# A change to a kernel

A Trainium2 kernel in raw Bass. Each change is traced through the code before it is run; then its result is given, and at the end why.

## The inputs

From the reference program:

~~~python
kernel_name = 'mk_recurrent_d1_jaxref_r8_2f67fb'
~~~

The reference program's inputs, by name, type and shape:

~~~text
L0_attn_x: float32 [4, 512, 128]
L0_attn_W_dkv: float32 [128, 32]
L0_attn_W_uk: float32 [32, 512]
L0_attn_W_uv: float32 [32, 512]
L0_attn_W_dq: float32 [128, 64]
L0_attn_W_uq: float32 [64, 512]
L0_attn_W_qr: float32 [64, 256]
L0_attn_W_kr: float32 [128, 32]
L0_attn_W_out: float32 [512, 128]
L0_attn_idx_wq: float32 [128, 256]
L0_attn_idx_wk: float32 [128, 64]
L0_attn_idx_w: float32 [4]
L0_attn_raw_delta: float32 [16]
L0_ffn_wqkv: float32 [2, 128, 1536]
L0_ffn_q_scale: float32 [2, 64]
L0_ffn_k_scale: float32 [2, 64]
L0_ffn_wo: float32 [2, 512, 128]
L0_ffn_ln_g: float32 [2, 128]
L0_ffn_ln_b: float32 [2, 128]
L0_ffn_w1: float32 [2, 128, 682]
L0_ffn_b1: float32 [2, 682]
L0_ffn_w2: float32 [2, 341, 128]
L0_ffn_b2: float32 [2, 128]
~~~

## The kernel

This version passes the check below. Parts that the changes do not touch are left out, as marked.

~~~python
from contextlib import ExitStack
import numpy as np
import concourse.bass as bass
from concourse import mybir
B, L, D = 4, 512, 128
P = 128
TILES = L // P
WIN = 64
NW_T = P // WIN
CKV, CQ, ROPE, HALF = 32, 64, 32, 16
HEADS, DH = 8, 64
IDX_HEADS = 4
TOPK = 96
FAR = TOPK - WIN
LAYERS = 2
INNER = HEADS * DH
HID = 341
HCH = [(0, 128), (128, 128), (256, HID - 256)]
PAIRS = HEADS // 2
SLOTS = 2 * WIN
SCALE = float((DH + ROPE) ** -0.5)
# ... lines 22 to 28 stand in the diff
    def add(self, name, width):
        self.at[name] = (self.n, self.n + width)
# ... lines 31 to 42 stand in the diff
        r.add(name, width)
    w = Columns()
    for name, width in (("dkv4", 128), ("dq", CQ), ("kr4", 128), ("kr4p", 128), ("idxq", IDX_HEADS * DH),
                        ("idxk2", 128), ("qr", 256), ("qrp", 256), ("qkv", LAYERS * 3 * INNER),
                        ("rot", LAYERS * 2 * INNER), ("wo", LAYERS * 4 * D), ("w1", LAYERS * 2 * HID),
                        ("w2", LAYERS * 3 * D), ("qks", LAYERS * 4), ("lng", LAYERS), ("lnb", LAYERS),
                        ("b1a", LAYERS * 3), ("b1g", LAYERS * 3), ("b2", LAYERS), ("idxw", IDX_HEADS),
# ... lines 50 to 52 left out
    for name, width in (("uqT", HEADS * CQ), ("ukT", HEADS * CKV), ("uvT", HEADS * CKV), ("out", HEADS * D)):
        s.add(name, width)
    return c, r, w, s
def constants():
    c, r, _, _ = layout()
    a = np.zeros((P, c.n), np.float32)
    def put(name, v):
# ... lines 60 to 66 stand in the diff
    half = np.arange(0, DH, 2, dtype=np.float32)
    inv = (1.0 / np.float32(10000.0) ** (half / np.float32(DH))).astype(np.float32)
    fr = (t[:, None] * inv[None, :]).astype(np.float32).astype(np.float64)
    fr = np.concatenate([fr, fr], 1)
    base = (half.astype(np.float64) + 0.4 * DH) / (1.4 * DH)
    power = (t.astype(np.float64) - L // 2) / float(WIN // 2)
# ... lines 73 to 75 left out
    for name, f in (("cos_q", np.cos(fr) * sc * 8.0), ("sin_q", np.sin(fr) * sc * 8.0 * sg),
                    ("cos_k", np.cos(fr) / sc), ("sin_k", np.sin(fr) / sc * sg)):
        put(name, np.tile(f.T, (2, 1)))
# ... lines 79 to 93 left out
    put("mask_a0", np.where(np.where(first, s >= WIN, al), 0.0, NEG))
    put("far_mask", np.where(p[None, :] <= p[:, None], 0.0, NEG))
    j = np.arange(FAR)[None, :]
    keep = j < (p[:, None] - (WIN - 1))
    put("keep0", keep)
    put("fill0", np.where(keep, 0, WIN + j))
# ... lines 100 to 107 stand in the diff
    rc = np.zeros((32, FAR, 32))
    rs = np.zeros((32, FAR, 32))
    for i in range(HALF):
        lo, hi = i, i + HALF
        rc[lo, :, lo] = rc[hi, :, hi] = np.cos(ang[:, i])
        rs[lo, :, lo] = rs[hi, :, hi] = -np.sin(ang[:, i])
# ... lines 114 to 118 left out
class Region:
    def __init__(self, full):
        self.full, self.jobs, self.read = full, {}, None
    def start(self, pe, job, read, count):
        assert job not in self.jobs, job
        self.jobs[job] = len(self.jobs) + 1
# ... lines 125 to 130 stand in the diff
    def __init__(self, sem):
        self.x_loaded = sem("x_loaded")
        self.dve_step = sem("dve_step")
# ... lines 134 to 136 left out
        self.xn_ready = sem("xn_ready")
        self.xnT_ready = sem("xnT_ready")
# ... lines 139 to 157 stand in the diff
        self.pT_ready = sem("pT_ready")
        self.o_ready = sem("o_ready")
# ... lines 160 to 163 left out
        self.rstdh_ready = sem("rstdh_ready")
        self.hn_ready = sem("hn_ready")
# ... lines 166 to 217 left out
def project(nc, b, k, scope):
    F, U32 = mybir.dt.float32, mybir.dt.uint32
    ALU, ACT, AX = mybir.AluOpType, mybir.ActivationFunctionType, mybir.AxisListType
# ... lines 221 to 253 stand in the diff
            mm = nc.tensor.matmul
            rZ.start(pe, "xnT", a.xnT_ready, 1)
            pe.wait_ge(a.xn_ready, TILES)
            for i in range(TILES):
# ... lines 258 to 291 stand in the diff
                    at = WIN + i * P - WIN * (1 - par)
                    last = mm(k.Z[:, par, :], hT[:, at:at + P], W("qkv", l * 3 * INNER + 2 * INNER, INNER),
                              start=True, stop=True)
                last.then_inc(rZ.full, 1)
# ... lines 296 to 315 stand in the diff
                pe.wait_ge(a.pT_ready, TILES * l + i + 1)
# ... lines 317 to 323 stand in the diff
                pe.wait_ge(a.hT_ready, 2 * l + 1)
                for n in range(8):
# ... lines 326 to 339 stand in the diff
                pe.wait_ge(a.o_ready, TILES * (l + 1))
                for c in range(PAIRS):
                    last = mm(k.Ub, W("wo", (l * PAIRS + c) * D, D), oT[:, c, :], start=(c == 0), stop=(c == PAIRS - 1))
                last.then_inc(rU.full, 1)
                rX.start(pe, f"mean{l}", a.hc_ready, l + 1)
                pe.wait_ge(a.hT_ready, 2 * l + 2)
                mm(k.X[:, 0, :], C("mean_ones"), hT[:, WIN:], start=True, stop=True).then_inc(rX.full, 1)
                rY.start(pe, f"var{l}", a.lnh_ready, l + 1)
                pe.wait_ge(a.sqh_ready, l + 1)
                mm(k.Y[:, 0, :], C("mean_ones"), sq[:, 0, :], start=True, stop=True).then_inc(rY.full, 1)
                pe.wait_ge(a.hng_ready, l + 1)
                for j, (off, n) in enumerate(HCH):
# ... lines 352 to 354 left out
                    mm(reg[0:n, 1, :], W("w1", l * 2 * HID + off, n), hng[:, :], start=True, stop=True).then_inc(r.full, 1)
# ... lines 356 to 359 left out
                last.then_inc(rU.full, 1)
        @block.sync
        def _(sp):
            sp.dma_start(k.x_in[:, :, :], k.x_d[bass.ds(b, 1), :, :].rearrange("a (i p) d -> p (a i) d", p=P)).then_inc(a.x_loaded, 16)
            sp.wait_ge(a.far_idx_ready, 1)
            for g in range(GR):
                sp.dma_start(k.scratch.rearrange("r (i g t) -> g r i t", g=GR, t=32)[g],
                             k.idx_h[32 * g:32 * g + 32, :, :]).then_inc(a.far_idx_stored, 16)
# ... lines 368 to 380 stand in the diff
        def _(act):
            op = nc.scalar.activation
            act.wait_ge(a.var_ready, 1)
            op(lnv[:, :], mv[:, :, 1], ACT.Ln, bias=C("eps")).then_inc(a.lnv_ready, 1)
            act.wait_ge(a.lnv_ready, 1)
# ... lines 386 to 418 stand in the diff
                    act.wait_ge(a.o_ready, TILES * l + i - 1)
# ... lines 420 to 449 stand in the diff
                    reg, r = pair(j)
                    act.wait_ge(r.full, r.nth(f"up{l}.{j}"))
                    if j >= 2:
                        act.wait_ge(a.hid_ready, 3 * l + j - 1)
                    op(gl[0:n, j % 2, :], reg[0:n, 0, :], ACT.Gelu, bias=W("b1g", 3 * l + j, 1, rows=n)).then_inc(a.gelu_ready, 1)
# ... lines 455 to 457 left out
        def _(dve):
            ve = nc.vector
            step = [0]
            def link(ins):
                step[0] += 1
# ... lines 463 to 469 stand in the diff
            for i in range(TILES):
                link(ve.bn_stats(stats[:, i, :], k.x_in[:, i, :]))
                ins = ve.bn_aggr(mv[:, i, :], stats[:, i, :])
            ins.then_inc(a.var_ready, 1)
            dve.wait_ge(a.rstd_ready, 1)
# ... lines 475 to 503 stand in the diff
                    link(ve.tensor_tensor(idx_f[:, :], idx_f[:, :], C("fill0"), ALU.add))
                link(ve.transpose(idx_t[:, :], idx_f[:, :]))
# ... lines 506 to 538 stand in the diff
            def copy_o(l, i):
# ... lines 540 to 563 stand in the diff
                dve.wait_ge(a.x1_ready, l + 1)
# ... lines 565 to 572 stand in the diff
                    dve.wait_ge(a.gelu_ready, 3 * l + j + 1)
                    ve.scalar_tensor_tensor(hid[0:n, j, :], reg[0:n, 1, :], W("b1a", 3 * l + j, 1, rows=n),
                                            gl[0:n, j % 2, :], ALU.add, ALU.mult).then_inc(a.hid_ready, 1)
                dve.wait_ge(rU.full, rU.nth(f"down{l}"))
                ve.scalar_tensor_tensor(x2[:, 1:], k.Ub, W("b2", l, 1), x1[:, 1:], ALU.add, ALU.add).then_inc(a.x2_ready, 1)
                dve.wait_ge(a.x2_ready, l + 1)
                x, off = x2, 1
def latents(nc, b, k, scope):
    F, BF = mybir.dt.float32, mybir.dt.bfloat16
    ALU, ACT = mybir.AluOpType, mybir.ActivationFunctionType
    a, C, W = k.sems, k.C, k.W
    def sb(name, shape, dt=F):
        return k.sb(name, shape, dt, scope)
# ... lines 586 to 592 left out
    rX, rY, rZ, rW = Region(a.x_full), Region(a.y_full), Region(a.z_full), Region(a.w_full)
    rU = Region(a.u_full)
    SOFT = ("kr", "qr0", "qr1")
    def tile(i):
        return slice(i * P, (i + 1) * P)
# ... lines 598 to 603 left out
    jobs = [(k.ckvS[:, :, 1, :], [k.CX[:, :, 32 * q:32 * q + 32] for q in range(3)], "r i d")]
# ... lines 605 to 614 left out
    with nc.Block() as block:
        @block.tensor
        def _(pe):
            mm = nc.tensor.matmul
            xnT = k.xnT[:, WIN:]
            rX.start(pe, "kr", a.soft_ready, 1)
            mm(k.X[:, 0, :], W("kr4"), xnT, start=True, stop=True)
            mm(k.X[:, 1, :], W("kr4p"), xnT, start=True, stop=True).then_inc(rX.full, 1)
            rZ.start(pe, "ckv", a.cq_ready, 1)
            mm(k.Z[0:CQ, 1, :], W("dq"), xnT, start=True, stop=True)
            mm(k.Z[:, 0, :], W("dkv4"), xnT, start=True, stop=True).then_inc(rZ.full, 1)
            rW.start(pe, "ckvs", a.ckvs_ready, 1)
            for i in range(TILES):
                for w in range(NW_T):
                    at = i * P + WIN * w
                    last = mm(k.Wb[:, (NW_T * i + w) * 32:(NW_T * i + w + 1) * 32], k.xnT[:, at:at + P],
                              W("dkv4", 0, CKV), start=True, stop=True)
            last.then_inc(rW.full, 1)
            pe.wait_ge(a.cq_ready, 1)
            for c in range(2):
# ... lines 635 to 637 left out
                mm(reg[:, 1, :], W("qrp", c * P, P, rows=CQ), cqT[:, :], start=True, stop=True).then_inc(r.full, 1)
            rU.start(pe, "qc0", a.qc_ready, 1)
            mm(k.Ub, k.m1[:, 0:P], cqT[:, :], start=True, stop=True).then_inc(rU.full, 1)
            rU.start(pe, "qc1", a.qc_ready, 2)
            mm(k.Ub, k.m1[:, P:2 * P], cqT[:, :], start=True, stop=True).then_inc(rU.full, 1)
# ... lines 643 to 651 left out
        def _(act):
            op = nc.scalar.activation
            def softplus_log(n):
                reg, r = soft_region(n)
                act.wait_ge(r.full, r.nth(SOFT[n]))
# ... lines 657 to 660 left out
                op(mag[:, :, :], mag[:, :, :], ACT.Exp, scale=-1.0).then_inc(a.expn_ready, 1)
                act.wait_ge(a.expn_ready, n + 1)
                op(mag[:, :, :], mag[:, :, :], ACT.Ln, bias=1.0).then_inc(a.log_ready, 1)
            def hi(s):
                if s == 0:
                    act.wait_ge(a.ckvs_ready, 1)
                elif s <= TILES:
                    reg, r = rank_region(s - 1)
                    act.wait_ge(r.full, r.nth(f"xr{s - 1}"))
# ... lines 670 to 673 left out
                op(jobs[s][1][0], jobs[s][0], ACT.Copy).then_inc(a.hi_ready, 1)
            def mid(s):
                act.wait_ge(a.rest_ready, s + 1)
                op(jobs[s][1][1], rest_of(s), ACT.Copy).then_inc(a.mid_ready, 1)
            softplus_log(0)
            act.wait_ge(rZ.full, rZ.nth("ckv"))
# ... lines 680 to 683 left out
            op(cqT[:, :], k.Z[0:CQ, 1, :], ACT.Copy).then_inc(a.cq_ready, 1)
            softplus_log(1)
            softplus_log(2)
            for c in range(2):
                act.wait_ge(rU.full, rU.nth(f"qc{c}"))
                op(k.qcT[:, c, :], k.Ub, ACT.Copy).then_inc(a.qc_ready, 1)
# ... lines 690 to 695 left out
        def _(pool):
            tt = nc.gpsimd.tensor_tensor
            for c in range(2):
                pool.wait_ge(a.soft_ready, c + 2)
                tt(pprod[:, 0, :], soft[:, c + 1, 0, :], C("tab_b_c"), ALU.mult).then_inc(a.pool_prod, 1)
                tt(pprod[:, 1, :], soft[:, c + 1, 1, :], C("tab_b_s"), ALU.mult).then_inc(a.pool_prod, 1)
                pool.wait_ge(a.pool_prod, 2 * c + 2)
                tt(k.qrB[:, c, :], pprod[:, 0, :], pprod[:, 1, :], ALU.add).then_inc(a.qb_ready, 1)
                pool.wait_ge(a.qb_ready, c + 1)
        @block.vector
        def _(dve):
            ve = nc.vector
            step = [0]
            def link(ins):
                step[0] += 1
                ins.then_inc(a.l_step, 1)
                dve.wait_ge(a.l_step, step[0])
            def softplus(n):
                reg, r = soft_region(n)
                dve.wait_ge(a.log_ready, n + 1)
                ve.scalar_tensor_tensor(soft[:, n, :, :], reg, 0.0, mag[:, :, :], ALU.max,
                                        ALU.add).then_inc(a.soft_ready, 1)
                dve.wait_ge(a.soft_ready, n + 1)
            def rotate(dst, n, done):
                link(ve.tensor_tensor(prod[:, 0, :], soft[:, n, 0, :], C("tab_a_c"), ALU.mult))
                link(ve.tensor_tensor(prod[:, 1, :], soft[:, n, 1, :], C("tab_a_s"), ALU.mult))
                ve.tensor_tensor(dst, prod[:, 0, :], prod[:, 1, :], ALU.add).then_inc(done, 1)
            def take_hi(s):
# ... lines 724 to 726 left out
                ve.tensor_tensor(rest_of(s), jobs[s][0], jobs[s][1][0], ALU.subtract).then_inc(a.rest_ready, 1)
            def lo(s):
                dve.wait_ge(a.mid_ready, s + 1)
                ve.tensor_tensor(jobs[s][1][2], rest_of(s), jobs[s][1][1], ALU.subtract).then_inc(a.lo_ready, 1)
# ... lines 731 to 738 left out
            dve.wait_ge(rW.full, rW.nth("ckvs"))
            ve.tensor_copy(k.ckvS[:, :, :, :], k.Wb[:, 0:TILES * NW_T * 32].rearrange("p (i w d) -> p i w d", w=NW_T, d=32)).then_inc(a.ckvs_ready, 1)
# ... lines 741 to 753 left out
        def _(sp):
            sp.wait_ge(a.lo_ready, len(jobs))
# ... lines 756 to 760 left out
def attend(nc, b, k, scope):
    F, BF, FH = mybir.dt.float32, mybir.dt.bfloat16, mybir.dt.float16
    ALU, ACT, AX = mybir.AluOpType, mybir.ActivationFunctionType, mybir.AxisListType
    a, C, W = k.sems, k.C, k.W
    def sb(name, shape, dt=F):
        return k.sb(name, shape, dt, scope)
# ... lines 767 to 777 left out
    nmax, bias = sb("jmax", [P, HEADS]), sb("jbias", [P, HEADS])
    rsum, rrec = sb("jsum", [P, HEADS]), sb("jrec", [P, HEADS])
# ... lines 780 to 783 left out
    rX, rY, rZ, rW = Region(a.x_full), Region(a.y_full), Region(a.z_full), Region(a.w_full)
    O2 = k.PS[:, 6:8, :]
    def tile(i):
        return slice(i * P, (i + 1) * P)
    def quad_region(o):
        return (k.Y, rY) if o % 2 == 0 else (k.Z, rZ)
    with nc.Block() as block:
        @block.tensor
        def _(pe):
            mm = nc.tensor.matmul
            def fetch(n):
# ... lines 795 to 801 left out
                last.then_inc(rZ.full, 1)
# ... lines 803 to 807 left out
                last.then_inc(rY.full, 1)
            def local_scores(i):
                rX.start(pe, f"ls{i}", a.lmasked, i + 1)
                for h in range(HEADS):
                    c, s0 = h // 4, (h % 4) * P
                    for w in range(NW_T):
                        t0 = i * P + w * WIN
# ... lines 815 to 835 left out
                    last = nc.tensor.transpose(k.X[:, h // 4, (h % 4) * P:(h % 4 + 1) * P], SC[:, i % 2, h, 0:SLOTS], C("ident"))
                last.then_inc(rX.full, 1)
            def weigh(i):
# ... lines 839 to 851 left out
                last.then_inc(rW.full, 1)
            def project_out(i):
# ... lines 854 to 862 left out
                nc.tensor.transpose(k.X[:, 1, 0:P], fT[:, :], C("ident")).then_inc(rX.full, 1)
# ... lines 864 to 905 left out
        def _(pool):
            for i in range(TILES):
                pool.wait_ge(a.jrecip_ready, i + 1)
                nc.gpsimd.tensor_tensor(SC[:, i % 2, :, :], SC[:, i % 2, :, :],
                                        rrec[:, :].unsqueeze(2).broadcast_to([P, HEADS, J]), ALU.mult).then_inc(a.jnormed, 1)
        @block.scalar
        def _(act):
            op = nc.scalar.activation
            def keep_content(n):
                q = n % QTR
                act.wait_ge(rZ.full, rZ.nth(f"gc{n}"))
# ... lines 917 to 920 left out
            for i in range(TILES):
# ... lines 922 to 929 left out
                for h in range(HEADS):
                    last = op(SC[:, i % 2, h, :], SC[:, i % 2, h, :], ACT.Exp, bias=bias[:, h:h + 1], scale=SCALE,
                              accum_out=rsum[:, h:h + 1])
# ... lines 933 to 945 left out
            def link(ins):
                step[0] += 1
                ins.then_inc(a.d_step, 1)
                dve.wait_ge(a.d_step, step[0])
# ... lines 950 to 1013 left out
def build(nc, x_d, const_d, rot_d, weights_d, setup_d, scratch, q_scratch, out_d):
    F, BF, FH, U32 = mybir.dt.float32, mybir.dt.bfloat16, mybir.dt.float16, mybir.dt.uint32
    ALU, ACT, AX = mybir.AluOpType, mybir.ActivationFunctionType, mybir.AxisListType
    cc, rr, ww, ss = layout()
    top = ExitStack()
    with top:
        def sb(name, shape, dt=F, ctx=top):
            return ctx.enter_context(nc.sbuf_tensor(name, shape, dt))
        def sem(name):
            return top.enter_context(nc.semaphore(name))
# ... lines 1024 to 1026 left out
        istack = sb("istack_bf", [96, 32], BF)
# ... lines 1028 to 1030 left out
        xnT = sb("xnT", [P, WIN + L])
        gate = sb("gate", [P, L])
        idx_h = sb("idx_h", [P, TILES, 32], FH)
        def C(name, rows=P):
            return consts[0:rows, cc.at[name][0]:cc.at[name][1]]
        def W(name, lo=0, width=None, r0=0, rows=P):
            s = ww.at[name][0] + lo
            return wts[r0:r0 + rows, s:(ww.at[name][1] if width is None else s + width)]
        PS = top.enter_context(nc.psum_tensor("PS", [P, 8, 512], F))
        X, Y, Z, Wb, Ub = PS[:, 0:2, :], PS[:, 2:4, :], PS[:, 4:6, :], PS[:, 6, :], PS[:, 7, :]
        loaded, setup_pe, setup_act, setup_dve = (sem(n) for n in ("loaded", "setup_pe", "setup_act", "setup_dve"))
        with ExitStack() as scope:
# ... lines 1043 to 1046 left out
            def S(name, lo, width):
                s = ss.at[name][0] + lo
                return setw[0:64, s:s + width]
            with nc.Block() as block:
# ... lines 1051 to 1066 left out
                def _(act):
# ... lines 1068 to 1070 left out
                    nc.scalar.activation(sig[:, 1:2], sig[:, 0:1], ACT.Sin, bias=C("negpi"),
                                         scale=float(2 * np.pi)).then_inc(setup_act, 1)
# ... lines 1073 to 1076 left out
                    def link(ins):
                        n[0] += 1
                        ins.then_inc(setup_dve, 1)
                        dve.wait_ge(setup_dve, n[0])
                    dve.wait_ge(loaded, 64)
                    link(nc.vector.memset(xnT[:, 0:WIN], 0.0))
                    link(nc.vector.tensor_copy(istack[:, :], C("istack", 96)))
# ... lines 1084 to 1103 left out
        k.sb, k.C, k.W, k.PS, k.X, k.Y, k.Z, k.Wb, k.Ub = sb, C, W, PS, X, Y, Z, Wb, Ub
        k.x_in, k.xnT, k.gate, k.idx_h, k.istack, k.m1, k.mo, k.rot_tab = x_in, xnT, gate, idx_h, istack, m1, mo, rot_tab
# ... lines 1106 to 1134 left out
def kernel(**inputs):
# ... lines 1136 to 1140 left out
    _, _, ww, ss = layout()
# ... lines 1142 to 1152 left out
    qks = np.stack([np.concatenate([s, s]) for l in range(LAYERS)
# ... lines 1154 to 1187 left out
~~~

## The check

Each version is built for the chip and then run in the instruction-level simulator with its race detector on. The run must end, and the outputs must be finite and agree with the reference within bounds. A version can fail by a data race, a semaphore race, a deadlock, NaN or inf, wrong values, a read of memory that it has not written, or a refusal by the build. The simulator fills memory that was never written with NaN and refuses most reads of bytes that still belong to an earlier tile.

## Change 1, to the kernel above

~~~diff
--- before.py
+++ after.py
@@ -22,7 +22,6 @@
 NEG = -1.0e30
 RB = 8
 GR = P // 32
-LN_SHIFT = 24
 class Columns:
     def __init__(self):
         self.at, self.n = {}, 0
@@ -31,12 +30,12 @@
         self.n += width
 def layout():
     c = Columns()
-    for name, width in (("ident", P), ("pair_ones", P), ("mean_ones", P), ("istack", 32),
+    for name, width in (("ident", P), ("pair_ones", 2), ("mean_ones", P), ("istack", 32),
                         ("cos_q", L), ("sin_q", L), ("cos_k", L), ("sin_k", L),
                         ("tab_a_c", L), ("tab_a_s", L), ("tab_b_c", L), ("tab_b_s", L),
                         ("mask_f0", P), ("mask_f", P), ("mask_a0", P), ("mask_a", P), ("far_mask", P),
                         ("keep0", FAR), ("fill0", FAR), ("iota", TILES), ("sgn", 1), ("eps", 1),
-                        ("tiny", 1), ("shift", 1), ("negpi", 1)):
+                        ("negpi", 1)):
         c.add(name, width)
     r = Columns()
     for name, width in (("rot_c", FAR * 32), ("rot_s", FAR * 32)):
@@ -60,7 +59,7 @@
         a[:, c.at[name][0]:c.at[name][1]] = v
     p = np.arange(P)
     put("ident", np.eye(P))
-    put("pair_ones", (p[:, None] // DH == p[None, :] // DH))
+    put("pair_ones", (p[:, None] // DH == np.arange(2)[None, :]))
     put("mean_ones", 1.0 / D)
     put("istack", (p[:, None] % 32 == np.arange(32)[None, :]) & (p[:, None] < 96))
     t = np.arange(L, dtype=np.float32)
@@ -100,8 +99,6 @@
     put("iota", p[:, None] + P * np.arange(TILES)[None, :])
     put("sgn", sgn[:, None])
     put("eps", 1e-5)
-    put("tiny", 2.0 ** -62)
-    put("shift", 0.5 * LN_SHIFT * np.log(2.0))
     put("negpi", -np.pi)
     rot = np.zeros((32, r.n), np.float32)
     ang = (WIN + np.arange(FAR))[:, None] * theta[None, :]
@@ -125,6 +122,8 @@
         if self.read:
             pe.wait_ge(*self.read)
         self.read = (read, count)
+    def more(self, job):
+        self.jobs[job] = len(self.jobs) + 1
     def nth(self, job):
         return self.jobs[job]
 class Signals:
@@ -139,19 +138,20 @@
         self.qi_ready = sem("qi_ready")
         self.ki_ready = sem("ki_ready")
         self.relu_ready = sem("relu_ready")
-        self.relu_used = sem("relu_used")
         self.far_idx_ready = sem("far_idx_ready")
         self.far_idx_stored = sem("far_idx_stored")
         self.hT_ready = sem("hT_ready")
         self.sq_ready = sem("sq_ready")
-        self.ln_ready = sem("ln_ready")
+        self.root_ready = sem("root_ready")
         self.rn_ready = sem("rn_ready")
+        self.zeroed = sem("zeroed")
         self.parts_ready = sem("parts_ready")
         self.ab_ready = sem("ab_ready")
-        self.qk_ready = sem("qk_ready")
+        self.k_ready = sem("k_ready")
         self.v_ready = sem("v_ready")
         self.masked_ready = sem("masked_ready")
         self.max_ready = sem("max_ready")
+        self.nbias_ready = sem("nbias_ready")
         self.prob_ready = sem("prob_ready")
         self.recip_ready = sem("recip_ready")
         self.prob_normed = sem("prob_normed")
@@ -221,33 +221,37 @@
     a, C, W = k.sems, k.C, k.W
     def sb(name, shape, dt=F):
         return k.sb(name, shape, dt, scope)
-    xn = sb("xn", [P, TILES, D])
+    def far_width(i):
+        return WIN + P * i
+    far_at = [sum(far_width(j) for j in range(i)) for i in range(TILES + 1)]
     stats, mv, lnv, rstd = sb("stats", [P, TILES, 6]), sb("mv", [P, TILES, 2]), sb("lnv", [P, TILES]), sb("rstd", [P, TILES])
-    qiT, kiT = sb("qiT", [P, 2, L]), sb("kiT", [P, L])
-    relu = sb("relu", [P, 2, 2, L])
-    score, best = sb("score", [P, L]), sb("best", [P, FAR])
+    qiT, kiZ = sb("qiT", [P, 2, L]), sb("kiZ", [P, 2, L])
+    relu = sb("relu", [P, 2, 2, far_at[TILES]])
+    score, best = sb("score", [P, 2, L]), sb("best", [P, FAR])
     idx_u, idx_f, idx_t = sb("idx_u", [P, FAR], U32), sb("idx_f", [P, FAR]), sb("idx_t", [P, FAR])
     hT = sb("hT", [P, WIN + L])
-    sq, lnr, rn = sb("sq", [P, 2, L]), sb("lnr", [P, L]), sb("rn", [P, 2, L])
-    pa, pb, ab = sb("pa", [P, 2, L]), sb("pb", [P, 2, L]), sb("ab", [P, 2, L])
-    qT, kT = sb("qT", [P, PAIRS, L]), sb("kT", [P, PAIRS, WIN + L])
+    sq, lnr, rn = sb("sq", [P, 2, L]), sb("lnr", [P, L]), sb("rn", [P, L])
+    root, rnorm = sb("root", [P, 2, PAIRS, TILES, 2]), sb("rnorm", [P, 2, PAIRS, TILES, 2])
+    pa, pb = sb("pa", [P, 2, L]), sb("pb", [P, 2, L])
+    ab, qT, kZ = sb("ab", [P, PAIRS, L]), sb("qT", [P, PAIRS, L]), sb("kZ", [P, PAIRS, 2, WIN + L])
     v = sb("v", [P, NW_T, TILES, INNER])
-    S = sb("S", [P, 2, HEADS, SLOTS])
-    nmax, rsum, rrec = sb("nmax", [P, 2, HEADS]), sb("rsum", [P, 2, HEADS]), sb("rrec", [P, 2, HEADS])
+    S = sb("S", [P, TILES, HEADS, SLOTS])
+    nmax, nbias = sb("nmax", [P, 2, HEADS]), sb("nbias", [P, 2, HEADS])
+    rsum, rrec = sb("rsum", [P, 2, HEADS]), sb("rrec", [P, 2, HEADS])
     pT, oT = sb("pT", [P, 2, HEADS, P]), sb("oT", [P, PAIRS, L])
     x1, x2 = sb("x1", [P, 1 + L]), sb("x2", [P, 1 + L])
-    hc, hn, hng = sb("hc", [P, L]), sb("hn", [P, L]), sb("hng", [P, L])
-    gl, hid = sb("gl", [P, 2, L]), sb("hid", [P, 3, L])
+    xn = pT[:, 0, 0:TILES, :]
+    spare = S[:, :, :, :].rearrange("p i h s -> p (i h s)").rearrange("p (n t) -> p n t", t=L)
+    hc, hn, hng, gl, hid = spare[:, 0, :], spare[:, 1, :], spare[:, 2, :], spare[:, 3:5, :], spare[:, 5:8, :]
     rX, rY, rZ = Region(a.x_full), Region(a.y_full), Region(a.z_full)
     rW, rU = Region(a.w_full), Region(a.u_full)
     def pair(n):
         return (k.X, rX) if n % 2 == 0 else (k.Y, rY)
-    def place(h):
-        return (h % 2) * PAIRS + h // 2
-    def far_width(i):
-        return WIN + P * i
+    def half(par):
+        return slice(DH * par, DH * par + DH)
     def tile(i):
         return slice(i * P, (i + 1) * P)
+    K, Q = 0, 1
     with nc.Block() as block:
         @block.tensor
         def _(pe):
@@ -258,34 +262,47 @@
                 last = nc.tensor.transpose(k.Z[:, 0, tile(i)], xn[:, i, :], C("ident"))
             last.then_inc(rZ.full, 1)
             pe.wait_ge(a.xnT_ready, 1)
+            rY.start(pe, "ki", a.ki_ready, 1)
+            mm(k.Y[:, 0, :], W("idxk2"), k.xnT[:, WIN:], start=True, stop=True).then_inc(rY.full, 1)
             rX.start(pe, "qi", a.qi_ready, 1)
             for c in range(2):
                 last = mm(k.X[:, c, :], W("idxq", c * P, P), k.xnT[:, WIN:], start=True, stop=True)
             last.then_inc(rX.full, 1)
-            rY.start(pe, "ki", a.ki_ready, 1)
-            mm(k.Y[:, 0, :], W("idxk2"), k.xnT[:, WIN:], start=True, stop=True).then_inc(rY.full, 1)
+            pe.wait_ge(a.zeroed, 1)
+            pe.wait_ge(a.ki_ready, 1)
             pe.wait_ge(a.qi_ready, 1)
-            pe.wait_ge(a.ki_ready, 1)
             for i in range(TILES):
                 for hp in range(2):
                     reg, r = pair(hp)
                     r.start(pe, f"idx{i}.{hp}", a.relu_ready, 2 * i + hp + 1)
                     for j in range(2):
-                        last = mm(reg[:, j, 0:far_width(i)], qiT[64 * j:64 * j + 64, hp, tile(i)],
-                                  kiT[64 * j:64 * j + 64, 0:far_width(i)], start=True, stop=True)
+                        last = mm(reg[:, j, 0:far_width(i)], qiT[:, hp, tile(i)], kiZ[:, j, 0:far_width(i)],
+                                  start=True, stop=True)
                     last.then_inc(r.full, 1)
             def qk(l, n):
-                c, which = n // 2, n % 2
+                c, which = n % PAIRS, 1 - n // PAIRS
                 reg, r = pair(n)
                 r.start(pe, f"qk{l}.{n}", a.parts_ready, 8 * l + n + 1)
                 mm(reg[:, 0, :], W("qkv", l * 3 * INNER + which * INNER + c * P, P), hT[:, WIN:], start=True, stop=True)
                 mm(reg[:, 1, :], W("rot", l * 2 * INNER + which * INNER + c * P, P), hT[:, WIN:],
                    start=True, stop=True).then_inc(r.full, 1)
             def square_sums(l, n):
-                reg, r = (k.Wb, rW) if n % 2 == 0 else (k.Ub, rU)
-                r.start(pe, f"ss{l}.{n}", a.ln_ready, 8 * l + n + 1)
+                if n == 0:
+                    rU.start(pe, f"ss{l}.{n}", a.root_ready, 2 * l + 2)
+                else:
+                    rU.more(f"ss{l}.{n}")
                 pe.wait_ge(a.sq_ready, 8 * l + n + 1)
-                mm(reg, C("pair_ones"), sq[:, n % 2, :], start=True, stop=True).then_inc(r.full, 1)
+                for i in range(TILES):
+                    at = (n * TILES + i) * 2
+                    last = mm(k.Ub[:, at:at + 2], sq[:, n % 2, tile(i)], C("pair_ones"), start=True, stop=True)
+                last.then_inc(rU.full, 1)
+            def spread_k(l, c):
+                rW.start(pe, f"rk{l}.{c}", a.k_ready, PAIRS * l + c + 1)
+                pe.wait_ge(a.rn_ready, 2 * l + 1)
+                for i in range(TILES):
+                    last = mm(k.Wb[:, tile(i)], rnorm[:, K, c, i, :].unsqueeze(2).broadcast_to([P, 2, DH]), C("ident"),
+                              start=True, stop=True)
+                last.then_inc(rW.full, 1)
             def values(l, i):
                 rZ.start(pe, f"v{l}.{i}", a.v_ready, TILES * l + i + 1)
                 for par in range(2):
@@ -296,20 +313,17 @@
             def scores(l, i):
                 reg, r = pair(i)
                 r.start(pe, f"s{l}.{i}", a.masked_ready, TILES * l + i + 1)
-                pe.wait_ge(a.qk_ready, 8 * l + 8)
                 for h in range(HEADS):
-                    r0, c = 64 * (h % 2), h // 2
                     for w in range(NW_T):
                         t0 = i * P + w * WIN
-                        last = mm(reg[64 * w:64 * w + 64, h % 2, c * P:(c + 1) * P],
-                                  qT[r0:r0 + 64, c, t0:t0 + WIN], kT[r0:r0 + 64, c, t0:t0 + SLOTS],
-                                  start=True, stop=True)
+                        last = mm(reg[64 * w:64 * w + 64, h // 4, (h % 4) * P:(h % 4 + 1) * P],
+                                  qT[:, h // 2, t0:t0 + WIN], kZ[:, h // 2, h % 2, t0:t0 + SLOTS], start=True, stop=True)
                 last.then_inc(r.full, 1)
             def prob_T(l, i):
                 rZ.start(pe, f"t{l}.{i}", a.pT_ready, TILES * l + i + 1)
                 pe.wait_ge(a.prob_normed, TILES * l + i + 1)
-                for u in range(HEADS):
-                    last = nc.tensor.transpose(k.Z[:, u // 4, (u % 4) * P:(u % 4 + 1) * P], S[:, i % 2, u, :], C("ident"))
+                for h in range(HEADS):
+                    last = nc.tensor.transpose(k.Z[:, h // 4, (h % 4) * P:(h % 4 + 1) * P], S[:, i, h, :], C("ident"))
                 last.then_inc(rZ.full, 1)
             def weigh_values(l, i):
                 rW.start(pe, f"o{l}.{i}", a.o_ready, TILES * l + i + 1)
@@ -317,7 +331,7 @@
                 for h in range(HEADS):
                     for w in range(NW_T):
                         last = mm(k.Wb[64 * (h % 2):64 * (h % 2) + 64, (h // 2) * P + w * WIN:(h // 2) * P + (w + 1) * WIN],
-                                  v[:, w, i, h * DH:(h + 1) * DH], pT[:, i % 2, place(h), w * WIN:(w + 1) * WIN],
+                                  v[:, w, i, h * DH:(h + 1) * DH], pT[:, i % 2, h, w * WIN:(w + 1) * WIN],
                                   start=True, stop=True)
                 last.then_inc(rW.full, 1)
             for l in range(LAYERS):
@@ -326,14 +340,23 @@
                     qk(l, n)
                     if n:
                         square_sums(l, n - 1)
-                    if n % 2:
-                        values(l, n // 2)
+                    if n > PAIRS:
+                        spread_k(l, n - PAIRS - 1)
                 square_sums(l, 7)
-                pe.wait_ge(a.v_ready, TILES * (l + 1))
+                spread_k(l, PAIRS - 1)
+                values(l, 0)
+                pe.wait_ge(a.ab_ready, 8 * l + 8)
+                pe.wait_ge(a.k_ready, PAIRS * (l + 1))
                 scores(l, 0)
-                for i in range(TILES):
-                    if i + 1 < TILES:
-                        scores(l, i + 1)
+                scores(l, 1)
+                values(l, 1)
+                scores(l, 2)
+                values(l, 2)
+                scores(l, 3)
+                prob_T(l, 0)
+                values(l, 3)
+                weigh_values(l, 0)
+                for i in range(1, TILES):
                     prob_T(l, i)
                     weigh_values(l, i)
                 rU.start(pe, f"wo{l}", a.x1_ready, l + 1)
@@ -368,13 +391,20 @@
             sp.wait_ge(a.far_idx_stored, 16 * GR)
         @block.gpsimd
         def _(pool):
+            for par in range(2):
+                nc.gpsimd.memset(kiZ[half(1 - par), par, :], 0.0)
+            for par in range(2):
+                nc.gpsimd.memset(kZ[half(1 - par), :, par, :], 0.0)
+                last = nc.gpsimd.memset(kZ[half(par), :, par, 0:WIN], 0.0)
+            last.then_inc(a.zeroed, 1)
             for l in range(LAYERS):
                 for n in range(8):
                     pool.wait_ge(a.parts_ready, 8 * l + n + 1)
-                    nc.gpsimd.tensor_tensor(ab[:, n % 2, :], pa[:, n % 2, :], pb[:, n % 2, :], ALU.add).then_inc(a.ab_ready, 1)
+                    dst = ab[:, n, :] if n < PAIRS else qT[:, n - PAIRS, :]
+                    nc.gpsimd.tensor_tensor(dst, pa[:, n % 2, :], pb[:, n % 2, :], ALU.add).then_inc(a.ab_ready, 1)
                 for i in range(TILES):
                     pool.wait_ge(a.recip_ready, TILES * l + i + 1)
-                    nc.gpsimd.tensor_tensor(S[:, i % 2, :, :], S[:, i % 2, :, :],
+                    nc.gpsimd.tensor_tensor(S[:, i, :, :], S[:, i, :, :],
                                             rrec[:, i % 2, :].unsqueeze(2).broadcast_to([P, HEADS, SLOTS]),
                                             ALU.mult).then_inc(a.prob_normed, 1)
         @block.scalar
@@ -386,33 +416,45 @@
             op(rstd[:, :], lnv[:, :], ACT.Exp, scale=-0.5).then_inc(a.rstd_ready, 1)
             act.wait_ge(rZ.full, rZ.nth("xnT"))
             op(k.xnT[:, WIN:], k.Z[:, 0, :], ACT.Copy).then_inc(a.xnT_ready, 1)
+            act.wait_ge(rY.full, rY.nth("ki"))
+            act.wait_ge(a.zeroed, 1)
+            for par in range(2):
+                last = op(kiZ[half(par), par, :], k.Y[half(par), 0, :], ACT.Copy)
+            last.then_inc(a.ki_ready, 1)
             act.wait_ge(rX.full, rX.nth("qi"))
             op(qiT[:, :, :], k.X, ACT.Copy).then_inc(a.qi_ready, 1)
-            act.wait_ge(rY.full, rY.nth("ki"))
-            op(kiT[:, :], k.Y[:, 0, :], ACT.Copy).then_inc(a.ki_ready, 1)
             for i in range(TILES):
                 for hp in range(2):
                     reg, r = pair(hp)
                     act.wait_ge(r.full, r.nth(f"idx{i}.{hp}"))
-                    if i:
-                        act.wait_ge(a.relu_used, 2 * (i - 1) + hp + 1)
-                    op(relu[:, hp, :, 0:far_width(i)], reg[:, :, 0:far_width(i)], ACT.Relu).then_inc(a.relu_ready, 1)
-            def norm(l, n):
-                reg, r = (k.Wb, rW) if n % 2 == 0 else (k.Ub, rU)
-                act.wait_ge(r.full, r.nth(f"ss{l}.{n}"))
-                if 8 * l + n:
-                    act.wait_ge(a.rn_ready, 8 * l + n)
-                op(lnr[:, :], reg, ACT.Ln, bias=C("tiny"), scale=float(2 ** LN_SHIFT)).then_inc(a.ln_ready, 1)
-                act.wait_ge(a.ln_ready, 8 * l + n + 1)
-                if 8 * l + n >= 2:
-                    act.wait_ge(a.qk_ready, 8 * l + n - 1)
-                op(rn[:, n % 2, :], lnr[:, :], ACT.Exp, bias=C("shift"), scale=-0.5).then_inc(a.rn_ready, 1)
+                    op(relu[:, hp, :, far_at[i]:far_at[i + 1]], reg[:, :, 0:far_width(i)], ACT.Relu).then_inc(a.relu_ready, 1)
+            def squares(l, n):
+                reg, r = pair(n)
+                act.wait_ge(r.full, r.nth(f"qk{l}.{n}"))
+                if n >= 2:
+                    act.wait_ge(rU.full, rU.nth(f"ss{l}.{n - 2}"))
+                elif l:
+                    act.wait_ge(rU.full, rU.nth(f"ss{l - 1}.{6 + n}"))
+                    act.wait_ge(rY.full, rY.nth(f"var{l - 1}"))
+                op(sq[:, n % 2, :], reg[:, 0, :], ACT.Square).then_inc(a.sq_ready, 1)
+            def norms(l, which):
+                act.wait_ge(rU.full, rU.nth(f"ss{l}.{PAIRS * which + PAIRS - 1}"))
+                if l:
+                    act.wait_ge(a.rn_ready, 2 * (l - 1) + which + 1)
+                at = which * PAIRS * TILES * 2
+                op(root[:, which, :, :, :].rearrange("p c i e -> p (c i e)"), k.Ub[:, at:at + PAIRS * TILES * 2],
+                   ACT.Sqrt).then_inc(a.root_ready, 1)
             def exps(l, i):
-                act.wait_ge(a.max_ready, TILES * l + i + 1)
+                act.wait_ge(a.nbias_ready, TILES * l + i + 1)
+                if i >= 2:
+                    act.wait_ge(a.recip_ready, TILES * l + i - 1)
                 for h in range(HEADS):
-                    last = op(S[:, i % 2, h, :], S[:, i % 2, h, :], ACT.Exp, bias=nmax[:, i % 2, h:h + 1],
-                              accum_out=rsum[:, i % 2, h:h + 1])
+                    last = op(S[:, i, h, :], S[:, i, h, :], ACT.Exp, bias=nbias[:, i % 2, h:h + 1],
+                              scale=rnorm[:, Q, h // 2, i, h % 2:h % 2 + 1], accum_out=rsum[:, i % 2, h:h + 1])
                 last.then_inc(a.prob_ready, 1)
+            def copy_v(l, i):
+                act.wait_ge(rZ.full, rZ.nth(f"v{l}.{i}"))
+                op(v[:, :, i, :], k.Z, ACT.Copy).then_inc(a.v_ready, 1)
             def copy_pT(l, i):
                 act.wait_ge(rZ.full, rZ.nth(f"t{l}.{i}"))
                 if i >= 2:
@@ -420,30 +462,27 @@
                 op(pT[:, i % 2, :, :], k.Z.rearrange("p a (h t) -> p (a h) t", h=4), ACT.Copy).then_inc(a.pT_ready, 1)
             for l in range(LAYERS):
                 for n in range(8):
-                    reg, r = pair(n)
-                    act.wait_ge(r.full, r.nth(f"qk{l}.{n}"))
-                    op(sq[:, n % 2, :], reg[:, 0, :], ACT.Square).then_inc(a.sq_ready, 1)
-                    if n:
-                        norm(l, n - 1)
-                    if n % 2:
-                        i = n // 2
-                        act.wait_ge(rZ.full, rZ.nth(f"v{l}.{i}"))
-                        op(v[:, :, i, :], k.Z, ACT.Copy).then_inc(a.v_ready, 1)
-                norm(l, 7)
+                    squares(l, n)
+                    if n == PAIRS:
+                        norms(l, K)
+                norms(l, Q)
+                copy_v(l, 0)
                 exps(l, 0)
+                copy_v(l, 1)
                 exps(l, 1)
+                copy_v(l, 2)
+                exps(l, 2)
                 copy_pT(l, 0)
-                exps(l, 2)
-                copy_pT(l, 1)
+                copy_v(l, 3)
                 exps(l, 3)
-                copy_pT(l, 2)
-                copy_pT(l, 3)
+                for i in range(1, TILES):
+                    copy_pT(l, i)
                 act.wait_ge(a.hc_ready, l + 1)
                 op(sq[:, 0, :], hc[:, :], ACT.Square).then_inc(a.sqh_ready, 1)
                 act.wait_ge(rY.full, rY.nth(f"var{l}"))
                 op(lnr[:, :], k.Y[:, 0, :], ACT.Ln, bias=C("eps")).then_inc(a.lnh_ready, 1)
                 act.wait_ge(a.lnh_ready, l + 1)
-                op(rn[:, 0, :], lnr[:, :], ACT.Exp, scale=-0.5).then_inc(a.rstdh_ready, 1)
+                op(rn[:, :], lnr[:, :], ACT.Exp, scale=-0.5).then_inc(a.rstdh_ready, 1)
                 act.wait_ge(a.hn_ready, l + 1)
                 op(hng[:, :], hn[:, :], ACT.Identity, bias=W("lnb", l, 1), scale=W("lng", l, 1)).then_inc(a.hng_ready, 1)
                 for j, (off, n) in enumerate(HCH):
@@ -463,7 +502,6 @@
                 ins.then_inc(a.dve_step, 1)
                 dve.wait_ge(a.dve_step, step[0])
             link(ve.memset(hT[:, 0:WIN], 0.0))
-            link(ve.memset(kT[:, :, 0:WIN], 0.0))
             link(ve.memset(x1[:, 0:1], 0.0))
             link(ve.memset(x2[:, 0:1], 0.0))
             dve.wait_ge(a.x_loaded, 16)
@@ -475,29 +513,23 @@
             for i in range(TILES):
                 ve.tensor_scalar(xn[:, i, :], k.x_in[:, i, :], mv[:, i, 0:1], rstd[:, i:i + 1], ALU.subtract,
                                  ALU.mult).then_inc(a.xn_ready, 1)
-            for i in range(TILES):
-                n = far_width(i)
-                for hp in range(2):
-                    dve.wait_ge(a.relu_ready, 2 * i + hp + 1)
-                    for j in range(2):
-                        h = 2 * hp + j
-                        if h == 0:
-                            link(ve.tensor_scalar(score[:, 0:n], relu[:, 0, 0, 0:n], W("idxw", 0, 1), None, ALU.mult))
-                        elif j == 0:
-                            link(ve.scalar_tensor_tensor(score[:, 0:n], relu[:, hp, j, 0:n], W("idxw", h, 1),
-                                                         score[:, 0:n], ALU.mult, ALU.add))
-                        else:
-                            ve.scalar_tensor_tensor(score[:, 0:n], relu[:, hp, j, 0:n], W("idxw", h, 1),
-                                                    score[:, 0:n], ALU.mult, ALU.add).then_inc(a.relu_used, 1)
-                            dve.wait_ge(a.relu_used, 2 * i + hp + 1)
+            def sum_heads(i):
+                n, at = far_width(i), slice(far_at[i], far_at[i + 1])
+                out = score[:, i % 2, 0:n]
+                dve.wait_ge(a.relu_ready, 2 * i + 2)
+                link(ve.tensor_scalar(out, relu[:, 0, 0, at], W("idxw", 0, 1), None, ALU.mult))
+                for h in range(1, IDX_HEADS):
+                    link(ve.scalar_tensor_tensor(out, relu[:, h // 2, h % 2, at], W("idxw", h, 1), out, ALU.mult, ALU.add))
                 c0 = max(n - P, 0)
-                link(ve.tensor_tensor(score[:, c0:n], score[:, c0:n], C("far_mask")[:, P - (n - c0):], ALU.add))
-                for q in range(FAR // 8):
-                    e = slice(8 * q, 8 * q + 8)
-                    link(ve.max(best[:, e], score[:, 0:n]))
-                    link(ve.max_index(idx_u[:, e], best[:, e], score[:, 0:n]))
-                    if q < FAR // 8 - 1:
-                        link(ve.match_replace(score[:, 0:n], best[:, e], score[:, 0:n], -3.0e38))
+                link(ve.tensor_tensor(score[:, i % 2, c0:n], score[:, i % 2, c0:n], C("far_mask")[:, P - (n - c0):], ALU.add))
+            def next_best(i, q):
+                n, e = far_width(i), slice(8 * q, 8 * q + 8)
+                out = score[:, i % 2, 0:n]
+                link(ve.max(best[:, e], out))
+                link(ve.max_index(idx_u[:, e], best[:, e], out))
+                if q < FAR // 8 - 1:
+                    link(ve.match_replace(out, best[:, e], out, -3.0e38))
+            def keep_indices(i):
                 link(ve.tensor_copy(idx_f[:, :], idx_u[:, :]))
                 if i == 0:
                     link(ve.tensor_tensor(idx_f[:, :], idx_f[:, :], C("keep0"), ALU.mult))
@@ -506,33 +538,47 @@
                 ins = ve.tensor_copy(k.idx_h[:, i, :], idx_t[:, :])
                 if i < TILES - 1:
                     link(ins)
-            ins.then_inc(a.far_idx_ready, 1)
+                else:
+                    ins.then_inc(a.far_idx_ready, 1)
             def shift_tokens(src, off):
                 link(ve.tensor_copy(hT[0:64, WIN:], src[0:64, off:off + L]))
                 ve.tensor_copy(hT[64:128, WIN:], src[64:128, off - 1:off - 1 + L]).then_inc(a.hT_ready, 1)
             def parts(l, n):
                 reg, r = pair(n)
-                cos, sin = (("cos_q", "sin_q"), ("cos_k", "sin_k"))[n % 2]
+                which = n // PAIRS
+                cos, sin = (("cos_k", "sin_k"), ("cos_q", "sin_q"))[which]
                 dve.wait_ge(r.full, r.nth(f"qk{l}.{n}"))
-                link(ve.scalar_tensor_tensor(pb[:, n % 2, :], reg[:, 1, :], W("qks", 4 * l + 2 * (n % 2) + 1, 1), C(sin),
+                if 8 * l + n >= 2:
+                    dve.wait_ge(a.ab_ready, 8 * l + n - 1)
+                link(ve.scalar_tensor_tensor(pb[:, n % 2, :], reg[:, 1, :], W("qks", 4 * l + 2 * (1 - which) + 1, 1), C(sin),
                                              ALU.mult, ALU.mult))
                 dve.wait_ge(a.sq_ready, 8 * l + n + 1)
-                ve.scalar_tensor_tensor(pa[:, n % 2, :], reg[:, 0, :], W("qks", 4 * l + 2 * (n % 2), 1), C(cos),
+                ve.scalar_tensor_tensor(pa[:, n % 2, :], reg[:, 0, :], W("qks", 4 * l + 2 * (1 - which), 1), C(cos),
                                         ALU.mult, ALU.mult).then_inc(a.parts_ready, 1)
-            def normed(l, n):
-                dve.wait_ge(a.ab_ready, 8 * l + n + 1)
-                dve.wait_ge(a.rn_ready, 8 * l + n + 1)
-                dst = qT[:, n // 2, :] if n % 2 == 0 else kT[:, n // 2, WIN:]
-                ve.scalar_tensor_tensor(dst, rn[:, n % 2, :], 1.0e12, ab[:, n % 2, :], ALU.min,
-                                        ALU.mult).then_inc(a.qk_ready, 1)
+            def inverse_norms(l, which):
+                dve.wait_ge(a.root_ready, 2 * l + which + 1)
+                r = rnorm[:, which, :, :, :]
+                link(ve.tensor_scalar(r, root[:, which, :, :, :], 1.0e-12, None, ALU.max))
+                ve.reciprocal(r, r).then_inc(a.rn_ready, 1)
+            def norm_k(l, c):
+                dve.wait_ge(a.ab_ready, 8 * l + c + 1)
+                dve.wait_ge(rW.full, rW.nth(f"rk{l}.{c}"))
+                link(ve.tensor_tensor(kZ[half(0), c, 0, WIN:], ab[half(0), c, :], k.Wb[half(0), :], ALU.mult))
+                ve.tensor_tensor(kZ[half(1), c, 1, WIN:], ab[half(1), c, :], k.Wb[half(1), :], ALU.mult).then_inc(a.k_ready, 1)
             def mask_max(l, i):
                 reg, r = pair(i)
                 dve.wait_ge(r.full, r.nth(f"s{l}.{i}"))
-                ve.tensor_tensor(S[:, i % 2, :, :], reg.rearrange("p a (h s) -> p (a h) s", h=4),
+                ve.tensor_tensor(S[:, i, :, :], reg.rearrange("p a (h s) -> p (a h) s", h=4),
                                  C("mask_f0" if i == 0 else "mask_f").unsqueeze(1).broadcast_to([P, HEADS, SLOTS]),
                                  ALU.add).then_inc(a.masked_ready, 1)
                 dve.wait_ge(a.masked_ready, TILES * l + i + 1)
-                ve.tensor_reduce(nmax[:, i % 2, :], S[:, i % 2, :, :], AX.X, ALU.max, negate=True).then_inc(a.max_ready, 1)
+                ve.tensor_reduce(nmax[:, i % 2, :], S[:, i, :, :], AX.X, ALU.max, negate=True).then_inc(a.max_ready, 1)
+                dve.wait_ge(a.max_ready, TILES * l + i + 1)
+                if i >= 2:
+                    dve.wait_ge(a.prob_ready, TILES * l + i - 1)
+                ve.tensor_tensor(nbias[:, i % 2, :].rearrange("p (c e) -> p c e", e=2),
+                                 nmax[:, i % 2, :].rearrange("p (c e) -> p c e", e=2), rnorm[:, Q, :, i, :],
+                                 ALU.mult).then_inc(a.nbias_ready, 1)
             def recips(l, i):
                 dve.wait_ge(a.prob_ready, TILES * l + i + 1)
                 ve.reciprocal(rrec[:, i % 2, :], rsum[:, i % 2, :]).then_inc(a.recip_ready, 1)
@@ -540,24 +586,40 @@
                 dve.wait_ge(rW.full, rW.nth(f"o{l}.{i}"))
                 ve.tensor_copy(oT[:, :, tile(i)], k.Wb.rearrange("p (c t) -> p c t", c=PAIRS)).then_inc(a.o_ready, 1)
             x, off = k.xnT, WIN
+            dve.wait_ge(a.xnT_ready, 1)
             for l in range(LAYERS):
                 shift_tokens(x, off)
                 for n in range(8):
                     parts(l, n)
-                    if n:
-                        normed(l, n - 1)
-                normed(l, 7)
+                    if n == 1:
+                        sum_heads(2 * l)
+                    if n == PAIRS:
+                        inverse_norms(l, K)
+                    if n > PAIRS:
+                        norm_k(l, n - PAIRS - 1)
+                norm_k(l, PAIRS - 1)
+                inverse_norms(l, Q)
+                dve.wait_ge(a.rn_ready, 2 * l + 2)
                 mask_max(l, 0)
+                next_best(2 * l, 0)
+                mask_max(l, 1)
                 recips(l, 0)
-                mask_max(l, 1)
+                next_best(2 * l, 1)
+                mask_max(l, 2)
                 recips(l, 1)
+                next_best(2 * l, 2)
+                mask_max(l, 3)
+                recips(l, 2)
+                next_best(2 * l, 3)
+                recips(l, 3)
+                keep_indices(2 * l)
+                sum_heads(2 * l + 1)
                 copy_o(l, 0)
-                mask_max(l, 2)
-                recips(l, 2)
+                next_best(2 * l + 1, 0)
                 copy_o(l, 1)
-                mask_max(l, 3)
-                recips(l, 3)
+                next_best(2 * l + 1, 1)
                 copy_o(l, 2)
+                next_best(2 * l + 1, 2)
                 copy_o(l, 3)
                 dve.wait_ge(rU.full, rU.nth(f"wo{l}"))
                 ve.tensor_tensor(x1[:, 1:], k.Ub, x[:, off:off + L], ALU.add).then_inc(a.x1_ready, 1)
@@ -565,8 +627,10 @@
                 shift_tokens(x1, 1)
                 dve.wait_ge(rX.full, rX.nth(f"mean{l}"))
                 ve.tensor_tensor(hc[:, :], hT[:, WIN:], k.X[:, 0, :], ALU.subtract).then_inc(a.hc_ready, 1)
+                next_best(2 * l + 1, 3)
+                keep_indices(2 * l + 1)
                 dve.wait_ge(a.rstdh_ready, l + 1)
-                ve.tensor_tensor(hn[:, :], hc[:, :], rn[:, 0, :], ALU.mult).then_inc(a.hn_ready, 1)
+                ve.tensor_tensor(hn[:, :], hc[:, :], rn[:, :], ALU.mult).then_inc(a.hn_ready, 1)
                 for j, (o, n) in enumerate(HCH):
                     reg, r = pair(j)
                     dve.wait_ge(r.full, r.nth(f"up{l}.{j}"))
~~~

### Trace

1. The hunks in order.
- Constants: `LN_SHIFT`, `tiny` and `shift` go; `pair_ones` shrinks from 128 columns to 2.
- `Region.more` adds a job without a wait. Semaphores: `relu_used`, `ln_ready`, `qk_ready` go; `root_ready`, `zeroed`, `k_ready`, `nbias_ready` come.
- Buffers: `xn` becomes a view of `pT`; `hc`, `hn`, `hng`, `gl`, `hid` become views of `S`, now four tiles deep. New `kiZ`, `kZ`, `root`, `rnorm`, `nbias`; `relu` and `score` grow.
- PE: zero-padded K operands; `square_sums` puts 8 columns per job in bank 7 (`Ub`); `spread_k` uses bank 6 (`Wb`); the order of `scores`, `values`, `prob_T` changes.
- Pool: memsets; adds go to `ab` or `qT`; multiplies on `S[:, i]`.
- ACT: `squares`, `norms`, `exps` with scale and `nbias`, `copy_v`.
- DVE: `sum_heads`, `next_best`, `keep_indices`, `inverse_norms`, `norm_k`, `nbias`, and a new order of `recips` and `copy_o`.

2. Space. The `project` buffers add to 136872 bytes per partition: index path 29344 (with statistics), `hT` 2304, `sq`/`lnr`/`rn` 8192, `root`/`rnorm` 512, `pa`/`pb` 8192, `ab`/`qT`/`kZ` 34816, `v` 16384, `S` 16384, small 256, `pT`/`oT` 16384, `x1`/`x2` 4104. Constants take 5097*4 = 20388, and printed weight columns 9650*4 = 38600. `x_in`, `xnT`, `gate`, `idx_h` add 6656. That is 202516 of about 212992. The widths of `m1`, `mo`, `rot_tab` and some columns are left out, so the total cannot be formed. No refusal is shown.

3. Views. `xn = pT[:, 0, 0:TILES, :]` is 4 x 128, as `[TILES, D]` was. Does `copy_pT(0, 0)` overwrite it early? ACT waits `rZ.nth("xnT")` first, which follows the four transposes that read `xn`. Closed. `S` holds 4*8*128 = 4096 floats, so `spare` has 8 rows of 512, and rows 5 to 7 are `hid`. DVE writes `hc` only after `wo{l}`, hence after every `prob_T`. In layer 1, `mask_max(1, 0)` comes after DVE waited on `down0`, which follows the up matmuls, and those follow `hng_ready`, so `hn` and `hng` are finished with. Closed.

4. Padding. Pool memsets the wrong halves and `kZ[half(par), :, par, 0:WIN]`. `norm_k` writes `kZ[half(par), c, par, WIN:]`, which is disjoint. PE waits `zeroed` >= 1 before the index matmuls. All 128 rows of `kiZ[:, j]` and `kZ[:, c, par]` are therefore written before they are contracted. Closed.

5. `spread_k`: the stationary operand is `[P, 2, DH]` broadcast, 128 columns, against `ident`. Output row m gets `rnorm` of token t and head half m // 64, which matches `ab[half]`. In `norm_k` only `ab` is SBUF and `k.Wb` is PSUM, a single PSUM input. Legal. For Q, the scale enters through `exps` and `nbias`; max times a positive factor stays the max. Values agree.

6. Adds. `parts(l, n)` waits `ab_ready` 8l+n-1 before rewriting `pb[:, n % 2]`: at n=2, l=0 that is 1, the Pool add of n=0. Closed.

7. `v_ready`. The blanket wait is gone. `prob_T(l, 1)` starts Z after `values(l, 3)`, so it waits `v_ready` 4l+4; `weigh_values(l, 0)` comes after Z's start for `t{l}.0`, which waited 4l+3. Every `v` tile read is written. Closed.

8. Deadlock. ACT runs v0, e0, v1, e1, v2, e2, pT0, v3, e3. PE runs values0, scores0, scores1, values1, scores2, values2, scores3, prob_T0, values3. DVE runs mask0, mask1, recips0, mask2, recips1, mask3, recips2, recips3. prob_T0 needs recips0, whose own wait needs only e0. values3 needs pT0, and e3 needs v3. No cycle appears.

9. Bank 7. `norms(l, K)` waits `ss{l}.3` and reads `k.Ub[:, 0:32]`. PE's next write there is `square_sums(l, 4)`, columns 32 to 39 of the same bank. It goes through `rU.more`, which waits for nothing, and `pe.wait_ge(a.sq_ready, 8 * l + 5)`. Does something order it after the Sqrt? ACT issues `squares(l, 4)`, which gives `sq_ready` 8l+5, before `norms(l, K)`. PE at n=5 does `qk(l, 5)` (waits `parts_ready` 8l+4), then `square_sums(l, 4)`. The first PE wait that implies the Sqrt is `rn_ready` 2l+1 inside `spread_k(l, 0)`, one call later. So a TensorE write and a ScalarE read of one bank and the same quadrants are unordered. The Trainium skill's PSUM page states that this pair raises a collision even at disjoint columns. This is a finding, in the first layer.

10. `rrec`. Pool's multiply for tile i reads `rrec[:, i % 2, :]`, and `recips(l, i)` writes it. Formerly `recips(l, 2)` stood after `copy_o(l, 0)`, whose wait on `o{l}.0` implied `prob_normed` 4l+1. Now `recips(l, 2)` follows `mask_max(l, 3)` with `copy_o(l, 0)` later. Does another wait replace it? With l=0:
- DVE waits `s0.3`: PE issues `scores(0, 3)` before `prob_T(0, 0)`, so it has not waited `prob_normed` 1.
- DVE waits `prob_ready` 3: `exps(0, 2)` waits `nbias_ready` 3 and `recip_ready` 1; the latter is DVE's own write, the Pool's start and not its end. ACT's `copy_pT(0, 0)` comes after `exps(0, 2)`.
- `copy_v(0, 2)` needs only `values(0, 2)`, also before `prob_T(0, 0)`.

No path carries Pool's completion of tile 0 to DVE. The reciprocal for tile 2 writes `rrec[:, 0, :]` while Pool may still be reading it for tile 0. For `recips(0, 3)`, `copy_pT(0, 0)` carries only `prob_normed` 1, and slot 1 needs 2: the same fault again.

11. `rsum`. `exps(l, 2)` rewrites `rsum[:, 0, :]` and waits `recip_ready` 4l+1. `nbias` slot 0 waits `prob_ready` 4l+1. Those reuses are guarded. `nmax` is reduced and read on DVE with `max_ready` between, and the later reduction follows the wait on `prob_ready`, itself after `nbias_ready`. Closed.

12. Index path. `score[:, i % 2]`: `sum_heads(1)` writes slot 1 after tile 0 is finished in slot 0. `idx_u` is converted by `keep_indices(0)` before `next_best(1, 0)`. `far_idx_ready` fires once, at i=3. Closed.

13. Weighing. The arithmetic holds and no cycle was found. Two unordered pairs stand in the printed lines: the bank 7 read against the matmul write, met first at n=5 of layer 0, and the `rrec` slot rewritten without `prob_normed`. The second is the same bytes on two engines. Both are missing orders, so the forecast is a data race; the space sum is the remaining doubt.

Verdict before the run: it fails with a data race (chance of passing: 5 in 100).

### Result

The version was refused by the build.

~~~text
AssertionError: matmul: the stationary operand (lhsT) lowers to [[64, 128], [1, 2], [0, 64]], which must be a [K, M] pattern with exactly one free dimension (got 3 dims including the partition dim); slice or rearrange lhsT so its free dims merge (the compiler back end: "RHS AP can only have one free dimension")
  line 1183, in build: project(nc, b, k, scope)
  line 256, in project: @block.tensor
  line 344, in _: spread_k(l, n - PAIRS - 1)
  line 303, in spread_k: last = mm(k.Wb[:, tile(i)], rnorm[:, K, c, i, :].unsqueeze(2).broadcast_to([P, 2, DH]), C("ident"),
~~~

## Trying a fix

The build refuses the stationary operand in `spread_k`. `rnorm[:, K, c, i, :]` holds two adjacent floats; `unsqueeze(2).broadcast_to([P, 2, DH])` gives free dims [1, 2] and [0, 64], which cannot merge, and 64 is the partition step. Step 5 checked the values of this operand, not its form. The repair must supply one free dimension: one matmul per head half, with `[P, 1]` broadcast to `[P, DH]`, into `k.Wb[half(e), tile(i)]`. That needs no buffer, unlike a copied spread of the norms. No other printed `mm` has a two-dimensional stationary operand. The refusal also hides steps 9 and 10, which hold: `square_sums(l, 4)` needs `root_ready` 2l+1, and `recips(l, i)` from i=2 needs `prob_normed` 4l+i-1.

~~~diff
--- before.py
+++ after.py
@@ -291,4 +291,6 @@
                     rU.start(pe, f"ss{l}.{n}", a.root_ready, 2 * l + 2)
                 else:
+                    if n == PAIRS:
+                        pe.wait_ge(a.root_ready, 2 * l + 1)
                     rU.more(f"ss{l}.{n}")
                 pe.wait_ge(a.sq_ready, 8 * l + n + 1)
@@ -301,6 +303,7 @@
                 pe.wait_ge(a.rn_ready, 2 * l + 1)
                 for i in range(TILES):
-                    last = mm(k.Wb[:, tile(i)], rnorm[:, K, c, i, :].unsqueeze(2).broadcast_to([P, 2, DH]), C("ident"),
-                              start=True, stop=True)
+                    for e in range(2):
+                        last = mm(k.Wb[half(e), tile(i)], rnorm[:, K, c, i, e:e + 1].broadcast_to([P, DH]), C("ident"),
+                                  start=True, stop=True)
                 last.then_inc(rW.full, 1)
             def values(l, i):
@@ -582,4 +585,6 @@
             def recips(l, i):
                 dve.wait_ge(a.prob_ready, TILES * l + i + 1)
+                if i >= 2:
+                    dve.wait_ge(a.prob_normed, TILES * l + i - 1)
                 ve.reciprocal(rrec[:, i % 2, :], rsum[:, i % 2, :]).then_inc(a.recip_ready, 1)
             def copy_o(l, i):
~~~

Each stationary operand now has the single free dim [0, 64], and the two halves fill all 128 rows of `Wb` before the one increment. `norms(l, K)` needs only `ss{l}.3`, issued before the new PE wait. The Pool multiply needs only the reciprocal of its own tile, so the new DVE waits close no cycle. Remaining doubts are the form of a zero-step stationary operand and a further missing order that the refusal hid; both weigh less than the closed faults. Chance of passing: 77 in 100.

The patched version passed the check.

The run confirms that the patch cures the refusal: the build accepts the zero-step operand. It was not run on a chip. That `norms(l, K)` needs only `ss{l}.3` is exact for layer 0 alone: in layer 1 it also waits for `rn_ready` 1, which layer 0 has already given, so no cycle follows. The two added waits were not tested alone, so the runs prove neither their need nor steps 9 and 10. They give up overlap of PE with the Sqrt and of DVE with Pool, and 16 spread matmuls per layer become 32. Q sums in the idle `k.Z` would be another place. "That needs no buffer, unlike a copied spread" is too strong: `S` is free then and could hold the copy.

## Why change 1 failed

The rule that decides the case comes from the builder's message: a matmul's stationary operand may have one free dimension. For the two free dims here, [1, 2] and [0, 64], to merge, the outer step would have to equal the inner step times the inner count, and 0 * 64 is not 1. Before the change no spread was needed: the 128-column `pair_ones` gave sums already repeated over each head half.

On a chip. The build refuses this version, so no program exists and nothing reaches a chip.

The trace in hindsight. Step 5 went wrong. It described "the stationary operand is `[P, 2, DH]` broadcast, 128 columns", checked which value each column carries, and then tested legality only for `norm_k`'s PSUM input. That a matmul's `lhsT` may have two free dims was assumed. The other broadcasts of this kind that are printed feed VectorE or Pool, so they were no precedent for TensorE.

The last step ranked the two races first, though a build refusal comes before any run. The failing version never ran, so the check did not show those races (steps 9 and 10). The reasoning stands on the code. The patched version closes both with waits, together with the operand, so its pass does not tell whether the check would have reported either. The space sum of step 2 recounts correctly.

To carry over. When a change gives a matmul a new stationary operand, broadcast or not, write out its [step, count] pairs and check that the free dims merge into one, as the builder's message demands; a correct column count and correct values do not show this.
